# LoRA embedding, relative-position attention and tree feed-forward over 4096 tokens

A Trainium2 kernel in raw Bass, and a series of changes to it. Each change is traced through the code, then its result is given.

The kernel runs three stages over eight groups of 512 tokens, each engine with its own program and its own unrolled or `Fori` group loop. Stage one gathers embeddings, adds the LoRA product, normalises, forms the query, key and value products, and splits queries and keys into three bf16 parts that go to DRAM. Stage two reloads them for attention with relative keys and values and adds the projected result to the residual; stage three evaluates a tree feed-forward. Products pass through the eight banks of `ps`, and many SBUF buffers are doubled by group parity or by step. Nothing orders the engines but counted semaphores, most of whose awaited values grow with the group number `g`.

## The inputs

The reference program's inputs, by name, type and shape:

~~~text
x: int32 [16, 256]
L0_tok_weight: float32 [50257, 256]
L0_tok_lora_A: float32 [50257, 8]
L0_tok_lora_B: float32 [8, 256]
L0_attn_Wattn: float32 [256, 768]
L0_attn_battn: float32 [768]
L0_attn_Wproj: float32 [256, 256]
L0_attn_bproj: float32 [256]
L0_attn_embk: float32 [256, 16]
L0_attn_embv: float32 [256, 16]
L0_ffn_W_in: float32 [2040, 256]
L0_ffn_b_in: float32 [2040]
L0_ffn_W_out: float32 [256, 2040]
~~~

## The kernel

This version passes the check below. Parts that the changes do not touch are left out, as marked.

~~~python
import math
import numpy as np
import concourse.bass as bass
from concourse import mybir
from contextlib import ExitStack
F32 = mybir.dt.float32
BF16 = mybir.dt.bfloat16
F32R = mybir.dt.float32r
U32 = mybir.dt.uint32
ALU = mybir.AluOpType
ACT = mybir.ActivationFunctionType
AX = mybir.AxisListType
P = 128
BATCH, T, C, H = 16, 256, 256, 16
HD = C // H
TOK = BATCH * T
G = 8
GT = TOK // G
TILES = GT // P
GB = GT // T
BH = GB * H
CM = C // P
RANK = 8
LORA_SCALE = 8 / math.sqrt(RANK)
QK_SCALE = 1 / math.sqrt(HD)
EPS = 1e-5
PAR, DEPTH = 8, 7
WT = 2 * PAR
Q_PARTS = (0, 0, 1, 1, 0, 2)
K_PARTS = (0, 1, 0, 1, 2, 0)
KS = len(Q_PARTS) * HD
MASK = -1e30
SPAN = T + P
BLOCK = 8
JC = 16
QT = T // 4
def need(eng, sem, count):
    if not (isinstance(count, int) and count <= 0):
        eng.wait_ge(sem, count)
def apart(eng, waits_done):
    eng.sem_inc(waits_done, 1)
def deep_groups(eng, prologue, body):
    prologue()
    body(0, 0, 0)
    body(1, 0, 1)
    with eng.Fori(0, 2) as i:
        body(i * 2 + 2, i + 1, 0)
        body(i * 2 + 3, i + 1, 1)
    body(6, 3, 0)
    body(7, 3, 1)
def beyond(g):
    return isinstance(g, int) and g >= G
def last(g):
    return isinstance(g, int) and g == G - 1
def first(g):
    return isinstance(g, int) and g == 0
def groups(eng, prologue, body, epilogue):
    prologue()
    body(0, 0, 0)
    with eng.Fori(0, 3) as i:
        body(i * 2 + 1, i, 1)
        body(i * 2 + 2, i + 1, 0)
    epilogue(G - 1, G // 2 - 1, 1)
def tower_kernel(nc, idx, tok_w, lora_a, lora_b, wattn, battn, vbias, wproj, bproj, embk_rev, embv_pad,
                 w_in, b_in, w_out, ident_in, tree_in, thr_in, out):
    ctx = ExitStack()
    with ctx:
        def sb(name, shape, dt=F32):
            return ctx.enter_context(nc.sbuf_tensor(name, shape, dt))
        def sem(name):
            return ctx.enter_context(nc.semaphore(name))
        def two(name):
            return [sem(f"{name}{n}") for n in range(2)]
        h_d = nc.dram_tensor("h_d", (TOK, C), F32, kind="Internal").ap()
        h2_d = nc.dram_tensor("h2_d", (TOK, C), F32, kind="Internal").ap()
        v_d = nc.dram_tensor("v_d", (TOK, C), F32, kind="Internal").ap()
        qk_d = nc.dram_tensor("qk_d", (2, 3, C, TOK), BF16, kind="Internal").ap()
        y1_d = nc.dram_tensor("y1_d", (C, TOK), F32, kind="Internal").ap()
        y2_d = nc.dram_tensor("y2_d", (C, TOK), F32, kind="Internal").ap()
        ps = ctx.enter_context(nc.psum_tensor("ps", [P, 8, 512], F32))
        def rows(dram, g):
            return dram[bass.ds(g * GT, GT), :].rearrange("(i p) c -> p i c", p=P)
# ... lines 83 to 87 left out
        CONSTS = 16 * 5
# ... lines 89 to 93 left out
        def sb1(name, shape, dt=F32):
            return stage1.enter_context(nc.sbuf_tensor(name, shape, dt))
# ... lines 96 to 122 left out
        LN_LINKS = 7
        def layer_norm(dve, call, src, st, mvt, lnt, dst, variance, std, done, chain, between=lambda: None):
            n = [call * LN_LINKS]
            def link(ins):
                n[0] = n[0] + 1
                ins.then_inc(chain, 1)
                dve.wait_ge(chain, n[0])
            for i in range(TILES):
                ins = nc.vector.bn_stats(st[:, i, :], src[:, i, :])
            link(ins)
            apart(dve, dve_waited)
            for i in range(TILES):
                ins = nc.vector.bn_aggr(mvt[:, i, :], st[:, i, :])
            link(ins)
            nc.vector.tensor_scalar(lnt[:, 0, :], mvt[:, :, 1], EPS, None, ALU.add).then_inc(variance, 1)
            between()
            dve.wait_ge(std, call + 1)
            link(nc.vector.reciprocal(lnt[:, 2, :], lnt[:, 1, :]))
            link(nc.vector.tensor_tensor(lnt[:, 3, :], lnt[:, 2, :], lnt[:, 2, :], ALU.mult))
            link(nc.vector.tensor_tensor(lnt[:, 3, :], lnt[:, 3, :], lnt[:, 0, :], ALU.mult))
            link(nc.vector.tensor_scalar(lnt[:, 3, :], lnt[:, 3, :], -0.5, 1.5, ALU.mult, ALU.add))
            link(nc.vector.tensor_tensor(lnt[:, 2, :], lnt[:, 2, :], lnt[:, 3, :], ALU.mult))
            for i in range(TILES):
                ins = nc.vector.tensor_scalar(dst[:, i, :], src[:, i, :], mvt[:, i, 0:1], lnt[:, 2, i:i + 1],
                                              ALU.subtract, ALU.mult)
            link_last = ins
            link_last.then_inc(done, 1)
        stage1.close()
        stage2 = ExitStack()
        def sb2(name, shape, dt=F32):
            return stage2.enter_context(nc.sbuf_tensor(name, shape, dt))
# ... lines 154 to 185 left out
        A_USES = SPAN // JC
        ROUND_AT = 21
# ... lines 188 to 190 left out
        A_ORDER = [n for c in range(4) for n in range(c, A_USES, 4)]
        A_AT = {6 + k: k for k in range(A_USES)}
        BACK_AT, YT_AT, PROJ_AT = (22, 23), (25, 26), (28, 30)
        COPIES = [0 if x < 4 or x >= BH - 3 else 1 for x in range(BH)]
        def copied(g, x):
            if x < 0:
                return copied(g - 1, x + BH)
            e = COPIES[x]
            return pt_copied[e], COPIES.count(e) * g + COPIES[:x + 1].count(e)
        def a_bank(g, k):
            return k % 2 if first(g) else 1
        def y2_bank(g, c):
            return 1 if last(g) and c % 2 == 1 else 7
        def tail_bank(g):
            return 0 if last(g) else 7
        def lagged(g, par, s, lag):
            if s >= lag:
                return [] if beyond(g) else [(g, par, s - lag)]
            return [] if first(g) else [(g - 1, 1 - par, s - lag + BH)]
        stage2.close()
        stage3 = ExitStack()
        def sb3(name, shape, dt=F32):
            return stage3.enter_context(nc.sbuf_tensor(name, shape, dt))
        wo_hi = sb3("wo_hi", [P, WT, C], F32R)
        raw = ExitStack()
        wi = raw.enter_context(nc.sbuf_tensor("wi", [P, CM, WT * P], F32))
        wo = raw.enter_context(nc.sbuf_tensor("wo", [P, WT, C], F32))
# ... lines 218 to 248 left out
        TAIL_BACK_AT, TAIL_YT_AT, TAIL_PROJ_AT = (2, 3), (4, 5), (6, 7)
        block = ctx.enter_context(nc.Block())
        def start_q(eng, g, par):
            for n, p in enumerate(Q_PARTS):
                src = qk_d[0, p, :, bass.ds(g * GT, GT)].rearrange("(h d) t -> d h t", d=HD)
                dst = q_stack[par][n * HD:(n + 1) * HD, :, :]
                eng.dma_start(dst.rearrange("d (h b) t -> d h (b t)", h=H), src).then_inc(q_loaded[par], 16)
        def start_v(eng, g, par):
            eng.dma_start(v_in[par][:], rows(v_d, g)).then_inc(v_loaded[par], 16)
        def start_k(eng, g, part):
            for n, p in enumerate(K_PARTS):
                src = qk_d[1, p, part * C // 2:(part + 1) * C // 2, bass.ds(g * GT, GT)].rearrange("(h d) t -> d h t", d=HD)
                dst = k_stack[n * HD:(n + 1) * HD, part * BH // 2:(part + 1) * BH // 2, :]
                eng.dma_start(dst.rearrange("d (h b) t -> d h (b t)", h=H // 2), src).then_inc(k_loaded[part], 16)
        @block.sync
        def _(sp):
            sp.dma_start(idx_sb[:], idx).then_inc(idx_loaded, 16)
            sp.dma_start(ident[:], ident_in).then_inc(consts, 16)
            sp.dma_start(small[:, 0:6], battn).then_inc(consts, 16)
            sp.dma_start(small[:, 8:8 + WT], b_in).then_inc(consts, 16)
            sp.dma_start(small[:, 24:26], thr_in).then_inc(consts, 16)
            sp.dma_start(lb[:], lora_b).then_inc(consts, 16)
            sp.dma_start(wa[:], wattn.rearrange("(m p) n -> p m n", p=P)).then_inc(w_loaded, 16)
            sp.dma_start(vb[:], vbias.to_broadcast([P, C])).then_inc(w_loaded, 16)
            def store_h(g, half, par):
                sp.wait_ge(h_made, g + 1)
                apart(sp, sp_waited)
                sp.dma_start(rows(h_d, g), h_new[par][:]).then_inc(h_stored[par], 16)
            def store_qkv(g, half, par):
                for u in range(4):
                    sp.wait_ge(qk_part3, 4 * g + u + 1)
                    apart(sp, sp_waited)
                    dst = qk_d[u // 2, :, (u % 2) * P:(u % 2 + 1) * P, bass.ds(g * GT, GT)]
                    sp.dma_start(dst.rearrange("n p t -> p n t"), parts[u][:]).then_inc(parts_stored[u], 16)
                sp.wait_ge(v_copied, 2 * (g + 1))
                apart(sp, sp_waited)
                sp.dma_start(rows(v_d, g), v_out[par][:]).then_inc(v_stored[par], 16)
            def body1(g, half, par):
                if not beyond(g + 2):
                    store_h(g + 2, half + 1, par)
                if last(g):
                    for s in parts_stored:
                        sp.wait_ge(s, 16)
                    sp.wait_ge(v_stored[0], 16)
                    start_q(sp, 0, 0)
                    start_v(sp, 0, 0)
                    start_k(sp, 0, 0)
                    start_k(sp, 0, 1)
                store_qkv(g, half, par)
            def load_q(g, par, half):
# ... lines 299 to 303 left out
                start_v(sp, g, par)
            def load_k(g, part):
                sp.wait_ge(att1_full, BH * (g - 1) + BH // 2 * (part + 1))
                apart(sp, sp_waited)
                start_k(sp, g, part)
            def first1():
                store_h(0, 0, 0)
                store_h(1, 0, 1)
# ... lines 312 to 320 left out
            def store_y(g):
                sp.wait_ge(y1_copied, 4 * (g + 1))
                apart(sp, sp_waited)
                for q in range(4):
                    dst = y1_d.rearrange("(a q d) t -> q d a t", q=4, d=HD)[q][:, :, bass.ds(g * GT, GT)]
                    sp.dma_start(dst, y1s[32 * q:32 * q + HD, :, :]).then_inc(y1_stored, 16)
                sp.wait_ge(y2_copied, 4 * (g + 1))
                apart(sp, sp_waited)
                for q in range(4):
                    for b in range(GB):
                        dst = y2_d.rearrange("(h d) t -> d h t", d=HD)[:, :, bass.ds(g * GT + b * T + q * QT, QT)]
                        src = y2s[32 * q:32 * q + HD, :, :].rearrange("p (h b) t -> p b h t", b=GB)[:, b]
                        sp.dma_start(dst, src).then_inc(y2_stored, 16)
                sp.wait_ge(y1_stored, 64 * (g + 1))
                apart(sp, sp_waited)
                need(sp, h2_stored, 16 * g)
                apart(sp, sp_waited)
                sp.dma_start(y1c[:], y1_d[:, bass.ds(g * GT, GT)].rearrange("(m p) t -> p m t", p=P)).then_inc(yc_loaded, 16)
                sp.wait_ge(y2_stored, 128 * (g + 1))
                apart(sp, sp_waited)
                sp.dma_start(y2c[:], y2_d[:, bass.ds(g * GT, GT)].rearrange("(m p) t -> p m t", p=P)).then_inc(yc_loaded, 16)
            def load_h1(g):
                sp.wait_ge(y_back, 2 * (g + 1))
                apart(sp, sp_waited)
                sp.dma_start(hin, rows(h_d, g)).then_inc(h_loaded, 16)
            def load_h(g, par):
                if first(g):
                    sp.wait_ge(y1_full, 4 * (G - 1))
                    sp.wait_ge(h2_stored, 16)
                elif isinstance(g, int) and g == 1:
                    sp.wait_ge(y1_full, 4 * G)
                need(sp, out_ready, g - 1)
                apart(sp, sp_waited)
                sp.dma_start(h3[par][:], rows(h2_d, g)).then_inc(h3_loaded[par], 16)
            def store_h2(g):
                sp.wait_ge(h2_ready, 2 * (g + 1))
                apart(sp, sp_waited)
                sp.dma_start(rows(h2_d, g), hin).then_inc(h2_stored, 16)
            def body2(g, half, par):
                load_q(g + 1, 1 - par, half + par)
                if not first(g):
                    load_k(g, 1)
                    store_y(g - 1)
                load_k(g + 1, 0)
                if not first(g):
                    load_h1(g - 1)
                    store_h2(g - 1)
            def last2(g, half, par):
                load_k(g, 1)
                store_y(g - 1)
                sp.wait_ge(y2_full, 4 * (G - 1))
                sp.dma_start(wi[:], w_in.rearrange("(m p) n -> p m n", p=P)).then_inc(w3_loaded, 16)
                sp.dma_start(wo[:], w_out.rearrange("(m p) n -> p m n", p=P)).then_inc(w3_loaded, 16)
                load_h(0, 0)
                load_h1(g - 1)
                store_h2(g - 1)
                store_y(g)
            groups(sp, lambda: None, body2, last2)
            def store(g, half, par):
                sp.wait_ge(out_ready, g + 1)
                apart(sp, sp_waited)
                sp.dma_start(rows(out, g), o3[par][:]).then_inc(out_stored[par], 16)
            def body3(g, half, par):
                if first(g):
                    load_h(1, 1)
                    load_h1(G - 1)
                    store_h2(G - 1)
                    sp.wait_ge(h2_stored, 16 * G)
                else:
                    load_h(g + 1, 1 - par)
                store(g, half, par)
            groups(sp, lambda: None, body3, store)
            for s in out_stored:
                sp.wait_ge(s, 16 * G // 2)
        @block.gpsimd
        def _(pool):
            pool.wait_ge(idx_loaded, 16)
            def gather(g, half, par):
                need(pool, h_made, g - 1)
                apart(pool, pool_waited)
                nc.gpsimd.tensor_copy(idx_g[par][:], idx_sb[:, bass.ds(g * TILES, TILES)]).then_inc(idx_ready, 1)
                pool.wait_ge(idx_ready, g + 1)
                apart(pool, pool_waited)
                for i in range(TILES):
                    off = bass.IndirectOffsetOnAxis(ap=idx_g[par][:, i:i + 1].bitcast(U32), axis=0)
                    pool.indirect_dma_start(staged[par][:, i, :], None, tok_w, off).then_inc(gathered[par], 16)
                    pool.indirect_dma_start(staged_a[par][:, i, :], None, lora_a, off).then_inc(gathered[par], 16)
            gather(0, 0, 0)
            gather(1, 0, 1)
            with pool.Fori(0, 3) as i:
                gather(i * 2 + 2, i + 1, 0)
                gather(i * 2 + 3, i + 1, 1)
            pool.wait_ge(gathered[1], 32 * TILES * G // 2)
            for n in range(2):
                nc.gpsimd.memset(q_stack[n][KS:KS + 1, :, :], 1.0).then_inc(ones_ready, 1)
            nc.gpsimd.memset(r_stack[0:KS, T:SPAN], 0.0).then_inc(ones_ready, 1)
            nc.gpsimd.memset(r_stack[KS:KS + 1, 0:T], 0.0).then_inc(ones_ready, 1)
            nc.gpsimd.memset(r_stack[KS:KS + 1, T:SPAN], MASK).then_inc(ones_ready, 1)
            pool.wait_ge(ek_split, 1)
            for n, part in enumerate(K_PARTS):
                pool.dma_start(r_stack[n * HD:(n + 1) * HD, 0:T], ekp[:, part, :]).then_inc(ek_stacked, 16)
            def tail(g):
                pool.wait_ge(yc_loaded, 32 * (g + 1))
                nc.gpsimd.tensor_tensor(y1c[:], y1c[:], y2c[:], ALU.add).then_inc(y_summed, 1)
                pool.wait_ge(h_loaded, 16 * (g + 1))
                for a in range(2):
                    pool.wait_ge(proj_ready, 2 * g + a + 1)
                    rows_a = slice(2 * a, 2 * a + 2)
                    nc.gpsimd.tensor_tensor(hin[:, rows_a], hin[:, rows_a], yn[:, rows_a], ALU.add).then_inc(h2_ready, 1)
            tail(0)
            with pool.Fori(0, 3) as i:
                tail(i * 2 + 1)
                tail(i * 2 + 2)
            tail(G - 1)
        @block.scalar
        def _(act):
            def copy_at(g):
                act.wait_ge(a_transposed, g + 1)
                nc.scalar.activation(at[:], ps[0:RANK, 0, :], ACT.Copy).then_inc(at_copied, 1)
            def root1(g):
                act.wait_ge(var_ready, g + 1)
                nc.scalar.activation(ln[:, 1, :], ln[:, 0, :], ACT.Sqrt).then_inc(std_ready, 1)
            def round_xt(g, par):
                act.wait_ge(x_transposed, g + 1)
                nc.scalar.activation(xt_hi[par][:], ps[:, 3:5, :], ACT.Copy).then_inc(xt_rounded, 1)
            def back1(g, u0, u1):
                for u in range(u0, u1):
                    act.wait_ge(qk_full, 4 * g + u + 1)
                    need(act, qk_part3, 4 * g + u - 3)
                    need(act, parts_stored[u], 16 * g)
                    bias = small[:, u:u + 1] if u < 2 else small[:, 4 + u:5 + u]
                    for dst in (x32[u][:], parts[u][:, 0, :]):
                        ins = nc.scalar.activation(dst, ps[:, 5 + u % 2, :], ACT.Identity, bias=bias,
                                                   scale=1.0 if u < 2 else QK_SCALE)
                    ins.then_inc(qk_copied, 1)
            def first1():
                copy_at(0)
                root1(0)
                copy_at(1)
                round_xt(0, 0)
                root1(1)
            def body1(g, half, par):
                if not beyond(g + 1):
                    round_xt(g + 1, 1 - par)
                if not beyond(g + 2):
                    copy_at(g + 2)
                back1(g, 0, 2)
                if not beyond(g + 2):
                    root1(g + 2)
                back1(g, 2, 4)
            act.wait_ge(consts, CONSTS)
            act.wait_ge(kb_ready, 1)
            act.wait_ge(w_loaded, 32)
            nc.scalar.activation(wa_hi[:], wa[:], ACT.Copy).then_inc(wa_rounded, 1)
            deep_groups(act, first1, body1)
            def copy_att2(g, half, par, k):
                n = A_ORDER[k]
                if k % (A_USES // 4) == 0:
                    need(act, y2_full, 4 * (g - 2) + n + 1)
                act.wait_ge(att2_full, A_USES * g + k + 1)
                nc.scalar.activation(att[par][:, :, n * JC:(n + 1) * JC],
                                     ps[:, a_bank(g, k), :].rearrange("p (j x) -> p x j", x=BH), ACT.Copy).then_inc(att2_copied, 1)
            def exps(g, half, par, x):
                act.wait_ge(max_ready, BH * g + x + 1)
                need(act, pt_full, BH * g + x - 1)
                sc, pr = ps[:, 2 + x % 2, :], probs[x % 2]
                h, b = x // GB, x % GB
                nc.scalar.activation(pr[:, 0:P], sc[:, 0:P], ACT.Exp, bias=neg_max[:, x, 0:1],
                                     accum_out=sums[par][:, h, b, 0:1])
                nc.scalar.activation(pr[:, P:SPAN], sc[:, P:SPAN], ACT.Exp, bias=neg_max[:, x, 1:2],
                                     accum_out=sums[par][:, h, b, 1:2]).then_inc(exp_done, 1)
            def copy_pt(g, half, par, x):
                act.wait_ge(pt_full, BH * g + x + 1)
                nc.scalar.activation(att[par][:, x, :], ps[:, 4 + x % 2, 0:SPAN], ACT.Copy).then_inc(pt_copied[0], 1)
            def copy_y1(g, nb):
                act.wait_ge(y1_full, 4 * g + nb + 1)
                need(act, y1_stored, 64 * g)
                nc.scalar.activation(y1s[:, nb, :], ps[:, 6, :], ACT.Copy).then_inc(y1_copied, 1)
            def tail_yt(g, m):
                act.wait_ge(yt_full, 2 * g + m + 1)
                nc.scalar.activation(yt[:, m, :], ps[:, tail_bank(g), :], ACT.Copy).then_inc(yt_copied, 1)
            def y1_done(g, s):
                if s >= 13 and (s - 13) % BLOCK == 0:
                    copy_y1(g, (s - 13) // BLOCK)
                if s == 5 and not first(g):
                    copy_y1(g - 1, 3)
            def pairs(g, par, s):
                for gg, pp, x in lagged(g, par, s, 2):
                    exps(gg, 0, pp, x)
                for gg, pp, x in lagged(g, par, s, 3):
                    if COPIES[x] == 0:
                        copy_pt(gg, 0, pp, x)
            def attention(g, half, par, following):
                for s in range(BH):
                    if not first(g) and s - 1 in YT_AT:
                        tail_yt(g - 1, YT_AT.index(s - 1))
                    y1_done(g, s)
# ... lines 518 to 524 left out
            def first2():
                for s, count in ((qk_full, 4 * G), (v_copied, 2 * G), (xt_ready, G), (h_stored[0], 8 * G), (h_stored[1], 8 * G)):
                    act.wait_ge(s, count)
                for n in range(A_USES):
                    copy_att2(0, 0, 0, n)
                act.wait_ge(stage1_done, 1)
            def last2(g, half, par):
                attention(g, half, par, False)
                for s in range(5):
                    pairs(g + 1, 1 - par, s)
                copy_y1(g, 3)
                act.wait_ge(w_split, PAR)
                act.dma_start(treef[:], tree_in).then_inc(tree_loaded, 16)
            def round_w(p):
                cols = slice(2 * P * p, 2 * P * (p + 1))
                nc.scalar.activation(wi_hi[:, :, cols], wi[:, :, cols], ACT.Copy)
                nc.scalar.activation(wo_hi[:, 2 * p:2 * p + 2, :], wo[:, 2 * p:2 * p + 2, :], ACT.Copy).then_inc(w_hi, 1)
            groups(act, first2, lambda g, half, par: attention(g, half, par, True), last2)
            def root3(g):
                act.wait_ge(var3, g + 1)
                nc.scalar.activation(ln3[:, 1, :], ln3[:, 0, :], ACT.Sqrt).then_inc(std3, 1)
            def copy_x3(g, par):
                act.wait_ge(x3_transposed, g + 1)
                nc.scalar.activation(x_hi[par][:], ps[:, 0:2, :], ACT.Copy).then_inc(x_rounded, 1)
            def silus(g, p):
                for m in range(2):
                    if m == 0:
                        act.wait_ge(dec_ready, PAR * g + p + 1)
                    else:
                        act.wait_ge(logit_full, WT * g + 2 * p + 2)
                    need(act, masked_ready, WT * g + 2 * (p - 2) + m + 1)
                    nc.scalar.activation(acts[p % 2][m][:], ps[:, 2 + m, :], ACT.Silu,
                                         bias=small[:, 8 + 2 * p + m:9 + 2 * p + m]).then_inc(acts_ready, 1)
            def high(g, p):
                for m in range(2):
                    act.wait_ge(masked_ready, WT * g + 2 * p + m + 1)
                    need(act, ffn_full, PAR * g + p - 1)
                    nc.scalar.activation(m_hi[p % 2][m][:], masked[p % 2][m][:], ACT.Copy).then_inc(hi_ready, 1)
            def first3():
                root3(0)
                copy_x3(0, 0)
            def trees(g, half, par, following):
                for p in range(PAR + 1):
                    if first(g) and p in TAIL_YT_AT:
                        tail_yt(G - 1, TAIL_YT_AT.index(p))
                    if p < PAR:
# ... lines 571 to 575 left out
                    if p == 7 and following:
                        copy_x3(g + 1, 1 - par)
            groups(act, first3, lambda g, half, par: trees(g, half, par, True),
                   lambda g, half, par: trees(g, half, par, False))
        @block.vector
        def _(dve):
            nc.vector.memset(ps[:, 6:8, :], 0.0).then_inc(psum_clear, 1)
            dve.wait_ge(consts, CONSTS)
            nc.vector.tensor_scalar(small[:, 6:8], small[:, 2:4], QK_SCALE, None, ALU.mult).then_inc(kb_ready, 1)
            dve.wait_ge(ek_loaded, 16)
            links = [0]
            def link(ins):
                links[0] += 1
                ins.then_inc(ek_chain, 1)
                dve.wait_ge(ek_chain, links[0])
            link(nc.vector.tensor_copy(ekp[:, 0, :], ek[:, 0, :]))
            link(nc.vector.tensor_tensor(ek[:, 1, :], ek[:, 0, :], ekp[:, 0, :], ALU.subtract))
            link(nc.vector.tensor_copy(ekp[:, 1, :], ek[:, 1, :]))
            nc.vector.tensor_tensor(ekp[:, 2, :], ek[:, 1, :], ekp[:, 1, :], ALU.subtract).then_inc(ek_split, 1)
            def front1(g, half, par, between=lambda: None):
                dve.wait_ge(gathered[par], 32 * TILES * (half + 1))
                dve.wait_ge(lora_ready, g + 1)
                need(dve, h_stored[par], 16 * half)
                for m in range(2):
                    ins = nc.vector.scalar_tensor_tensor(
                        h_new[par][:, 2 * m:2 * m + 2, :], ps[:, 1 + m, :].rearrange("p (i c) -> p i c", i=2), LORA_SCALE,
                        staged[par][:, 2 * m:2 * m + 2, :], ALU.mult, ALU.add)
                ins.then_inc(h_made, 1)
                dve.wait_ge(h_made, g + 1)
                need(dve, x_transposed, g)
                layer_norm(dve, g, h_new[par], stats, mv, ln, xn, var_ready, std_ready, xn_ready, dve_chain,
                           between)
            def back1(g, half, par, u0, u1):
                for u in range(u0, u1):
                    dve.wait_ge(qk_copied, 4 * g + u + 1)
                    nc.vector.tensor_tensor(rest[u % 2][:], x32[u][:], parts[u][:, 0, :], ALU.subtract).then_inc(qk_rest, 1)
                    dve.wait_ge(qk_rest, 4 * g + u + 1)
                    nc.vector.tensor_copy(parts[u][:, 1, :], rest[u % 2][:]).then_inc(qk_part2, 1)
                    dve.wait_ge(qk_part2, 4 * g + u + 1)
                    nc.vector.tensor_tensor(parts[u][:, 2, :], rest[u % 2][:], parts[u][:, 1, :], ALU.subtract).then_inc(qk_part3, 1)
            def low_xt(g, par):
                dve.wait_ge(xt_rounded, g + 1)
                nc.vector.tensor_tensor(xt_lo[par][:], ps[:, 3:5, :], xt_hi[par][:].bitcast(F32), ALU.subtract).then_inc(xt_ready, 1)
            def back1_v(g, half, par, m):
                dve.wait_ge(v_full, 2 * g + m + 1)
                nc.vector.tensor_tensor(v_out[par][:, 2 * m:2 * m + 2, :], ps[:, 7, :].rearrange("p (i c) -> p i c", i=2),
                                            vb[:, :].unsqueeze(1).to_broadcast([P, 2, C]), ALU.add).then_inc(v_copied, 1)
            def first1():
                front1(0, 0, 0)
                dve.wait_ge(wa_rounded, 1)
                nc.vector.tensor_tensor(wa_lo[:], wa[:], wa_hi[:].bitcast(F32), ALU.subtract).then_inc(wa_split, 1)
                low_xt(0, 0)
                front1(1, 0, 1)
            def body1(g, half, par):
                if not beyond(g + 1):
                    low_xt(g + 1, 1 - par)
                back1_v(g, half, par, 0)
                back1(g, half, par, 0, 1)
                if not beyond(g + 2):
                    front1(g + 2, half + 1, par, lambda: back1(g, half, par, 1, 2))
                else:
                    back1(g, half, par, 1, 2)
                back1_v(g, half, par, 1)
                back1(g, half, par, 2, 4)
                if not beyond(g + 1):
                    need(dve, v_stored[1 - par], 16 * (half + par))
            dve.wait_ge(w_loaded, 32)
            dve.wait_ge(psum_clear, 1)
            deep_groups(dve, first1, body1)
            def add(g, half, par, x):
                dve.wait_ge(att1_full, BH * g + x + 1)
                if x == 0:
                    dve.wait_ge(att2_copied, A_USES * (g + 1))
                row = att[par][:, x, :]
                nc.vector.tensor_tensor(row, ps[:, 0, 0:SPAN], row, ALU.add).then_inc(scores_ready, 1)
            def maxima(g, half, par, x):
                dve.wait_ge(st_full, BH * g + x + 1)
                nc.vector.tensor_reduce(neg_max[:, x, :], ps[:, 2 + x % 2, 0:SPAN].rearrange("p (n s) -> p n s", n=3),
                                        AX.X, ALU.max, negate=True).then_inc(maxes, 1)
                dve.wait_ge(maxes, BH * g + x + 1)
                nc.vector.tensor_tensor(neg_max[:, x, 1:2], neg_max[:, x, 1:2], neg_max[:, x, 2:3], ALU.min).then_inc(max_ready, 1)
            def copy_pt(g, half, par, x):
                dve.wait_ge(pt_full, BH * g + x + 1)
                nc.vector.tensor_copy(att[par][:, x, :], ps[:, 4 + x % 2, 0:SPAN]).then_inc(pt_copied[1], 1)
            def copy_y2(g, c):
                dve.wait_ge(y2_full, 4 * g + c + 1)
                need(dve, y2_stored, 128 * g)
                nc.vector.tensor_copy(y2s[:, :, c * JC:(c + 1) * JC],
                                      ps[:, y2_bank(g, c), :].rearrange("p (j x) -> p x j", x=BH)).then_inc(y2_copied, 1)
# ... lines 665 to 677 left out
            def tail_proj(g, a):
                dve.wait_ge(proj_full, 2 * g + a + 1)
                nc.vector.tensor_tensor(yn[:, 2 * a:2 * a + 2, :], ps[:, tail_bank(g), :].rearrange("p (i c) -> p i c", i=2),
                                        bp[:, :].unsqueeze(1).to_broadcast([P, 2, C]), ALU.add).then_inc(proj_ready, 1)
            def pairs(g, par, s):
                for gg, pp, x in lagged(g, par, s, 1):
                    maxima(gg, 0, pp, x)
                for gg, pp, x in lagged(g, par, s, 3):
                    if COPIES[x] == 1:
                        copy_pt(gg, 0, pp, x)
            def attention(g, half, par):
                for s in range(BH):
                    if not first(g):
                        if s - 1 in BACK_AT:
                            tail_norm(g - 1, 1 - par, BACK_AT.index(s - 1))
# ... lines 693 to 698 left out
            def last2(g, half, par):
                attention(g, half, par)
                for s in range(5):
                    pairs(g + 1, 1 - par, s)
                for p in range(PAR):
                    cols = slice(2 * P * p, 2 * P * (p + 1))
                    dve.wait_ge(w_hi, p + 1)
                    nc.vector.tensor_tensor(wi_lo[:, :, cols], wi[:, :, cols], wi_hi[:, :, cols].bitcast(F32), ALU.subtract)
                    nc.vector.tensor_tensor(wo_lo[:, 2 * p:2 * p + 2, :], wo[:, 2 * p:2 * p + 2, :],
                                            wo_hi[:, 2 * p:2 * p + 2, :].bitcast(F32), ALU.subtract).then_inc(w_split, 1)
                    if p % 2 == 1:
                        copy_y2(g, p // 2)
            dve.wait_ge(w2_loaded, 48)
            groups(dve, lambda: None, attention, last2)
            def front3(g, half, par):
                dve.wait_ge(h3_loaded[par], 16 * (half + 1))
                need(dve, x3_transposed, g)
                layer_norm(dve, g, h3[par], stats3, mv3, ln3, xn3, var3, std3, xn3_ready, chain3)
            def decide(g, p):
                dve.wait_ge(logit_full, WT * g + 2 * p + 1)
                need(dve, reach_full, WT * g + 2 * (p - 1))
                b = small[:, 8 + 2 * p:9 + 2 * p]
                nc.vector.tensor_scalar(dec[p % 2][:], ps[:, 2, :], b, 0.0, ALU.add, ALU.is_gt).then_inc(dec_ready, 1)
# ... lines 722 to 728 left out
            def low(g, p):
                for m in range(2):
                    dve.wait_ge(hi_ready, WT * g + 2 * p + m + 1)
                    need(dve, ffn_full, PAR * g + p - 1)
                    nc.vector.tensor_tensor(m_lo[p % 2][m][:], masked[p % 2][m][:], m_hi[p % 2][m][:].bitcast(F32),
                                            ALU.subtract).then_inc(lo_ready, 1)
            def low_x3(g, par):
                dve.wait_ge(x_rounded, g + 1)
                nc.vector.tensor_tensor(x_lo[par][:], ps[:, 0:2, :], x_hi[par][:].bitcast(F32), ALU.subtract).then_inc(xt3_ready, 1)
            def finish(g, half, par):
                dve.wait_ge(ffn_full, PAR * (g + 1))
                for m in range(2):
                    ins = nc.vector.tensor_tensor(o3[par][:, 2 * m:2 * m + 2, :], ps[:, 6 + m, :].rearrange("p (i c) -> p i c", i=2),
                                                  h3[par][:, 2 * m:2 * m + 2, :], ALU.add)
                ins.then_inc(out_ready, 1)
# ... lines 744 to 762 left out
            def first3():
                dve.wait_ge(w_split, PAR)
                front3(0, 0, 0)
                low_x3(0, 0)
                dve.wait_ge(tree_loaded, 16)
                nc.vector.tensor_copy(tree[:], treef[:]).then_inc(tree_ready, 1)
            groups(dve, first3, lambda g, half, par: trees(g, half, par, True),
                   lambda g, half, par: trees(g, half, par, False))
        @block.tensor
        def _(pe):
            pe.wait_ge(consts, CONSTS)
            pe.wait_ge(w_loaded, 32)
            def front1_a(g, half, par):
                pe.wait_ge(gathered[par], 32 * TILES * (half + 1))
                need(pe, at_copied, g)
                need(pe, lora_ready, g)
                for i in range(TILES):
                    ins = nc.tensor.transpose(ps[0:RANK, 0, i * P:(i + 1) * P], staged_a[par][:, i, :], ident[:])
                ins.then_inc(a_transposed, 1)
            def front1_lora(g):
                pe.wait_ge(at_copied, g + 1)
                need(pe, h_made, g)
                for i in range(TILES):
                    ins = nc.tensor.matmul(ps[:, 1 + i // 2, (i % 2) * C:(i % 2 + 1) * C], at[:, i * P:(i + 1) * P],
                                           lb[:], start=True, stop=True)
                ins.then_inc(lora_ready, 1)
            def front1_x(g, half, par):
# ... lines 790 to 794 left out
                ins.then_inc(x_transposed, 1)
            def qk(g, half, par, u0, u1):
                for u in range(u0, u1):
                    need(pe, qk_copied, 4 * g + u - 1)
                    terms = [(a, b, m) for m in range(CM) for a, b in ((wa_hi, xt_hi), (wa_lo, xt_hi), (wa_hi, xt_lo))]
                    for n, (a, b, m) in enumerate(terms):
                        ins = nc.tensor.matmul(ps[:, 5 + u % 2, :], a[:, m, u * P:(u + 1) * P], b[par][:, m, :],
                                               start=(n == 0), stop=(n == len(terms) - 1))
                    ins.then_inc(qk_full, 1)
            def value(g, half, par, a):
                need(pe, v_copied, 2 * g + a)
                terms = [(x, w, m) for m in range(CM) for x, w in ((xt_hi, wa_hi), (xt_hi, wa_lo), (xt_lo, wa_hi))]
                for i in range(2):
                    t = 2 * a + i
                    for n, (x, w, m) in enumerate(terms):
                        ins = nc.tensor.matmul(ps[:, 7, i * C:(i + 1) * C], x[par][:, m, t * P:(t + 1) * P],
                                               w[:, m, 2 * C:3 * C], start=(n == 0), stop=(n == len(terms) - 1))
                ins.then_inc(v_full, 1)
            def first1():
                front1_a(0, 0, 0)
                front1_lora(0)
                front1_a(1, 0, 1)
                front1_x(0, 0, 0)
                front1_lora(1)
                pe.wait_ge(wa_split, 1)
            def body1(g, half, par):
                if not beyond(g + 1):
                    front1_x(g + 1, half + par, 1 - par)
                if not beyond(g + 2):
                    front1_a(g + 2, half + 1, par)
                pe.wait_ge(xt_ready, g + 1)
                value(g, half, par, 0)
                qk(g, half, par, 0, 1)
                if not beyond(g + 2):
                    front1_lora(g + 2)
                qk(g, half, par, 1, 2)
                value(g, half, par, 1)
                qk(g, half, par, 2, 4)
            pe.wait_ge(psum_clear, 1)
            deep_groups(pe, first1, body1)
            def relative_keys(g, half, par, k):
                if k == 0:
                    pe.wait_ge(q_loaded[par], 16 * len(Q_PARTS) * (half + 1))
                if first(g):
                    need(pe, att2_copied, k - 1)
                else:
                    pe.wait_ge(att2_copied, A_USES * g + k)
                for j in range(JC):
                    col = A_ORDER[k] * JC + j
                    u = col if col < T else col - T
                    t = col if col < T else col - P
                    ins = nc.tensor.matmul(ps[:, a_bank(g, k), j * BH:(j + 1) * BH], r_stack[:, T - 1 - u:T - 1 - u + P],
                                           q_stack[par][:, :, t], start=True, stop=True)
                ins.then_inc(att2_full, 1)
            def keys(g, half, par, x):
                if x % (BH // 2) == 0:
                    pe.wait_ge(k_loaded[x // (BH // 2)], 16 * len(K_PARTS) * (g + 1))
                if first(g) and x == 0:
                    pe.wait_ge(att2_copied, A_USES)
                need(pe, scores_ready, BH * g + x)
# ... lines 855 to 863 left out
            def to_columns(g, half, par, x):
                pe.wait_ge(exp_done, BH * g + x + 1)
                if x >= 2 or not first(g):
                    pe.wait_ge(*copied(g, x - 2))
                for n in range(3):
# ... lines 869 to 885 left out
            def relative_values(g, par, j0, j1):
                for n in range(j0, j1):
# ... lines 888 to 892 left out
                    elif j == 0:
                        pe.wait_ge(y2_copied, 4 * g + c - (1 if last(g) else 0))
                    for q in range(4):
                        t = q * QT + n
# ... lines 897 to 951 left out
            def first2():
                for n in range(A_USES):
                    relative_keys(0, 0, 0, n)
            def last2(g, half, par):
                attention(g, half, par, False)
                for s in range(5):
                    for lag, step in ((1, to_rows), (3, to_columns), (5, values)):
                        for gg, pp, x in lagged(g + 1, 1 - par, s, lag):
                            if gg == g:
                                step(g, None, par, x)
                relative_values(g, par, 0, 4 * JC)
# ... lines 963 to 1035 left out
def kernel(x, L0_tok_weight, L0_tok_lora_A, L0_tok_lora_B, L0_attn_Wattn, L0_attn_battn, L0_attn_Wproj,
# ... lines 1037 to 1039 left out
    def by_tile(a):
        a = a.reshape(PAR, 2 * P - 1, -1)
        gap = np.zeros((PAR, 1, a.shape[2]), a.dtype)
        return np.concatenate([a[:, :P - 1], gap, a[:, P - 1:]], axis=1).reshape(WT * P, -1)
# ... lines 1044 to 1067 left out
    args = [nc.dram_tensor(k, v.shape, mybir.dt.from_np(v.dtype), kind="ExternalInput").ap() for k, v in arrays.items()]
    out = nc.dram_tensor("out", (TOK, C), F32, kind="ExternalOutput").ap()
# ... lines 1070 to 1073 left out
~~~

## The check

Each version is built for the chip and then run in the instruction-level simulator with its race detector on. The run must end, and the outputs must be finite and agree with the reference within bounds. A version can fail by a data race (a PSUM bank conflict among them), a semaphore race, a deadlock, NaN or inf, wrong values, a read of memory that it has not written, or a refusal by the build. The simulator fills memory that was never written with NaN and refuses most reads of bytes that still belong to an earlier tile.

## Change 1, to the kernel above

~~~diff
--- before.py
+++ after.py
@@ -823,13 +823,12 @@
                 if not beyond(g + 2):
                     front1_a(g + 2, half + 1, par)
                 pe.wait_ge(xt_ready, g + 1)
+                qk(g, half, par, 0, 1)
                 value(g, half, par, 0)
-                qk(g, half, par, 0, 1)
                 if not beyond(g + 2):
                     front1_lora(g + 2)
-                qk(g, half, par, 1, 2)
+                qk(g, half, par, 1, 4)
                 value(g, half, par, 1)
-                qk(g, half, par, 2, 4)
             pe.wait_ge(psum_clear, 1)
             deep_groups(pe, first1, body1)
             def relative_keys(g, half, par, k):
~~~

In `body1` on the tensor engine, the first `qk` call now precedes `value(g, half, par, 0)`, and `value(g, half, par, 1)` follows all four `qk` products. Two things are to be checked: whether the tensor, scalar and vector engines meet their `qk_copied`, `v_full` and `qk_part3` waits without a cycle, and whether `value` overwrites bank 7 of `ps` only after `back1_v` has read it.

The tensor engine now runs step 0, `value(g, half, par, 0)`, `front1_lora(g + 2)`, steps 1 to 3, then `value(g, half, par, 1)`. At step `u`, `need(pe, qk_copied, 4 * g + u - 1)` asks for group `g`'s copy 0 at `u` = 2 and copy 1 at `u` = 3. The scalar engine makes both in `back1(g, 0, 2)`, ahead of `root1(g + 2)`, with `qk_part3` needs of 4g - 3 and 4g - 2, which belong to group g - 1. On the vector engine, `front1` raises `var_ready` before its `between`, and from other engines `between` awaits only `qk_copied` 4g + 2. `back1_v` for `m` = 1 awaits `v_full` 2g + 2, behind step 3, which needs nothing later than copy 1. The waits close no cycle.

Bank 7 is read by `back1_v`, which raises `v_copied` twice a group. `need(pe, v_copied, 2 * g + a)` asks 2g, the second read of group g - 1, then 2g + 1, the first read of group `g`. Each overwrite therefore follows the read of what it replaces.

Verdict: it passes the check.

Result: the version passed the check.

## Change 2, to the kernel above

~~~diff
--- before.py
+++ after.py
@@ -443,16 +443,18 @@
             def round_xt(g, par):
                 act.wait_ge(x_transposed, g + 1)
                 nc.scalar.activation(xt_hi[par][:], ps[:, 3:5, :], ACT.Copy).then_inc(xt_rounded, 1)
-            def back1(g, u0, u1):
-                for u in range(u0, u1):
-                    act.wait_ge(qk_full, 4 * g + u + 1)
-                    need(act, qk_part3, 4 * g + u - 3)
-                    need(act, parts_stored[u], 16 * g)
-                    bias = small[:, u:u + 1] if u < 2 else small[:, 4 + u:5 + u]
-                    for dst in (x32[u][:], parts[u][:, 0, :]):
-                        ins = nc.scalar.activation(dst, ps[:, 5 + u % 2, :], ACT.Identity, bias=bias,
-                                                   scale=1.0 if u < 2 else QK_SCALE)
-                    ins.then_inc(qk_copied, 1)
+            def copy_qk(g, u):
+                act.wait_ge(qk_full, 4 * g + u + 1)
+                need(act, qk_part3, 4 * g + u - 3)
+                need(act, parts_stored[u], 16 * g)
+                bias = small[:, u:u + 1] if u < 2 else small[:, 4 + u:5 + u]
+                for dst in (x32[u][:], parts[u][:, 0, :]):
+                    ins = nc.scalar.activation(dst, ps[:, 5 + u % 2, :], ACT.Identity, bias=bias,
+                                               scale=1.0 if u < 2 else QK_SCALE)
+                ins.then_inc(qk_copied, 1)
+            def second_part(g, u):
+                act.wait_ge(qk_rest, 4 * g + u + 1)
+                nc.scalar.activation(parts[u][:, 1, :], rest[u % 2][:], ACT.Copy).then_inc(qk_part2, 1)
             def first1():
                 copy_at(0)
                 root1(0)
@@ -464,10 +466,15 @@
                     round_xt(g + 1, 1 - par)
                 if not beyond(g + 2):
                     copy_at(g + 2)
-                back1(g, 0, 2)
+                copy_qk(g, 0)
+                second_part(g, 0)
+                copy_qk(g, 1)
                 if not beyond(g + 2):
                     root1(g + 2)
-                back1(g, 2, 4)
+                second_part(g, 1)
+                for u in range(2, 4):
+                    copy_qk(g, u)
+                    second_part(g, u)
             act.wait_ge(consts, CONSTS)
             act.wait_ge(kb_ready, 1)
             act.wait_ge(w_loaded, 32)
@@ -605,14 +612,12 @@
                 need(dve, x_transposed, g)
                 layer_norm(dve, g, h_new[par], stats, mv, ln, xn, var_ready, std_ready, xn_ready, dve_chain,
                            between)
-            def back1(g, half, par, u0, u1):
-                for u in range(u0, u1):
-                    dve.wait_ge(qk_copied, 4 * g + u + 1)
-                    nc.vector.tensor_tensor(rest[u % 2][:], x32[u][:], parts[u][:, 0, :], ALU.subtract).then_inc(qk_rest, 1)
-                    dve.wait_ge(qk_rest, 4 * g + u + 1)
-                    nc.vector.tensor_copy(parts[u][:, 1, :], rest[u % 2][:]).then_inc(qk_part2, 1)
-                    dve.wait_ge(qk_part2, 4 * g + u + 1)
-                    nc.vector.tensor_tensor(parts[u][:, 2, :], rest[u % 2][:], parts[u][:, 1, :], ALU.subtract).then_inc(qk_part3, 1)
+            def rest_of(g, u):
+                dve.wait_ge(qk_copied, 4 * g + u + 1)
+                nc.vector.tensor_tensor(rest[u % 2][:], x32[u][:], parts[u][:, 0, :], ALU.subtract).then_inc(qk_rest, 1)
+            def third_part(g, u):
+                dve.wait_ge(qk_part2, 4 * g + u + 1)
+                nc.vector.tensor_tensor(parts[u][:, 2, :], rest[u % 2][:], parts[u][:, 1, :], ALU.subtract).then_inc(qk_part3, 1)
             def low_xt(g, par):
                 dve.wait_ge(xt_rounded, g + 1)
                 nc.vector.tensor_tensor(xt_lo[par][:], ps[:, 3:5, :], xt_hi[par][:].bitcast(F32), ALU.subtract).then_inc(xt_ready, 1)
@@ -621,22 +626,29 @@
                 nc.vector.tensor_tensor(v_out[par][:, 2 * m:2 * m + 2, :], ps[:, 7, :].rearrange("p (i c) -> p i c", i=2),
                                             vb[:, :].unsqueeze(1).to_broadcast([P, 2, C]), ALU.add).then_inc(v_copied, 1)
             def first1():
-                front1(0, 0, 0)
                 dve.wait_ge(wa_rounded, 1)
                 nc.vector.tensor_tensor(wa_lo[:], wa[:], wa_hi[:].bitcast(F32), ALU.subtract).then_inc(wa_split, 1)
+                front1(0, 0, 0)
                 low_xt(0, 0)
                 front1(1, 0, 1)
             def body1(g, half, par):
                 if not beyond(g + 1):
                     low_xt(g + 1, 1 - par)
                 back1_v(g, half, par, 0)
-                back1(g, half, par, 0, 1)
+                rest_of(g, 0)
+                def between():
+                    third_part(g, 0)
+                    rest_of(g, 1)
                 if not beyond(g + 2):
-                    front1(g + 2, half + 1, par, lambda: back1(g, half, par, 1, 2))
+                    front1(g + 2, half + 1, par, between)
                 else:
-                    back1(g, half, par, 1, 2)
+                    between()
+                third_part(g, 1)
                 back1_v(g, half, par, 1)
-                back1(g, half, par, 2, 4)
+                rest_of(g, 2)
+                rest_of(g, 3)
+                third_part(g, 2)
+                third_part(g, 3)
                 if not beyond(g + 1):
                     need(dve, v_stored[1 - par], 16 * (half + par))
             dve.wait_ge(w_loaded, 32)
~~~

The copy into `parts[u][:, 1, :]` moves from the vector to the scalar engine, `back1` is split into smaller steps on both, and `wa_lo` is computed before `front1(0, 0, 0)`. Two things are to be checked: whether every `rest_of` write to `rest[u % 2]` is ordered after the `third_part` read two steps earlier, and whether the `qk_rest`, `qk_part2` and `std_ready` waits form no cycle.

`rest_of(1, 0)` writes `rest[0]`, which `third_part(0, 2)` reads while raising `qk_part3` to 3. The write awaits `qk_copied` 5, raised by `copy_qk(1, 0)`, which itself awaited `qk_part3` 1 and `parts_stored[0]` 16. The newest vector step the scalar engine has awaited by then is `qk_rest` 4, in `second_part(0, 3)`. That is `rest_of(0, 3)`, which stands before `third_part(0, 2)` in `body1`. In between, `back1_v` awaits `v_full` 3, which reaches back to `v_copied` 2, raised before `rest_of(0, 2)`.

No awaited count covers the read, so the write of `rest[0]` races with it. On a chip the vector queue is strict FIFO and three vector instructions stand between the two, so the order may well hold there; the simulator's rule asks for an awaited count.

At the second place, `var_ready` rises before `between`. `rest_of(g, 1)` needs `copy_qk(g, 1)`, which precedes `root1(g + 2)`; then `std_ready` arrives, and `second_part(g, 1)` finds `qk_rest` 4g + 2 and supplies `third_part(g, 1)`. There is no cycle.

Verdict: it fails with a data race.

Result: the version failed with a data race.

~~~text
RaceCondition: Single-core race (core 0)
WRITE(rest0) without proper synchronization with prior op READ(rest0) which is DVE instruction #78, but this WRITE is only synchronized with DVE instructions through #77.
Prior Instruction I-3089 : DVE TensorTensor wait:S[qk_part2]>=3 out=[dt.bfloat16@parts2_set+1024:[[1536, 128], [1, 512]]] in=[dt.float32@rest0_set:[[512, 128], [1, 512]], dt.bfloat16@parts2_set+512:[[1536, 128], [1, 512]]] op=AluOpType.subtract  update:S[qk_part3]++1
Current Instruction I-3097 : DVE TensorTensor wait:S[qk_copied]>=5 out=[dt.float32@rest0_set:[[512, 128], [1, 512]]] in=[dt.float32@x32_0_set:[[512, 128], [1, 512]], dt.bfloat16@parts0_set:[[1536, 128], [1, 512]]] op=AluOpType.subtract  update:S[qk_rest]++1
~~~

## Change 3, on top of change 1

~~~diff
--- before.py
+++ after.py
@@ -443,16 +443,18 @@
             def round_xt(g, par):
                 act.wait_ge(x_transposed, g + 1)
                 nc.scalar.activation(xt_hi[par][:], ps[:, 3:5, :], ACT.Copy).then_inc(xt_rounded, 1)
-            def back1(g, u0, u1):
-                for u in range(u0, u1):
-                    act.wait_ge(qk_full, 4 * g + u + 1)
-                    need(act, qk_part3, 4 * g + u - 3)
-                    need(act, parts_stored[u], 16 * g)
-                    bias = small[:, u:u + 1] if u < 2 else small[:, 4 + u:5 + u]
-                    for dst in (x32[u][:], parts[u][:, 0, :]):
-                        ins = nc.scalar.activation(dst, ps[:, 5 + u % 2, :], ACT.Identity, bias=bias,
-                                                   scale=1.0 if u < 2 else QK_SCALE)
-                    ins.then_inc(qk_copied, 1)
+            def copy_qk(g, u):
+                act.wait_ge(qk_full, 4 * g + u + 1)
+                need(act, qk_part3, 4 * g + u - 3)
+                need(act, parts_stored[u], 16 * g)
+                bias = small[:, u:u + 1] if u < 2 else small[:, 4 + u:5 + u]
+                for dst in (x32[u][:], parts[u][:, 0, :]):
+                    ins = nc.scalar.activation(dst, ps[:, 5 + u % 2, :], ACT.Identity, bias=bias,
+                                               scale=1.0 if u < 2 else QK_SCALE)
+                ins.then_inc(qk_copied, 1)
+            def second_part(g, u):
+                act.wait_ge(qk_rest, 4 * g + u + 1)
+                nc.scalar.activation(parts[u][:, 1, :], rest[u % 2][:], ACT.Copy).then_inc(qk_part2, 1)
             def first1():
                 copy_at(0)
                 root1(0)
@@ -464,10 +466,16 @@
                     round_xt(g + 1, 1 - par)
                 if not beyond(g + 2):
                     copy_at(g + 2)
-                back1(g, 0, 2)
+                copy_qk(g, 0)
+                second_part(g, 0)
+                copy_qk(g, 1)
                 if not beyond(g + 2):
                     root1(g + 2)
-                back1(g, 2, 4)
+                second_part(g, 1)
+                copy_qk(g, 2)
+                copy_qk(g, 3)
+                second_part(g, 2)
+                second_part(g, 3)
             act.wait_ge(consts, CONSTS)
             act.wait_ge(kb_ready, 1)
             act.wait_ge(w_loaded, 32)
@@ -605,14 +613,13 @@
                 need(dve, x_transposed, g)
                 layer_norm(dve, g, h_new[par], stats, mv, ln, xn, var_ready, std_ready, xn_ready, dve_chain,
                            between)
-            def back1(g, half, par, u0, u1):
-                for u in range(u0, u1):
-                    dve.wait_ge(qk_copied, 4 * g + u + 1)
-                    nc.vector.tensor_tensor(rest[u % 2][:], x32[u][:], parts[u][:, 0, :], ALU.subtract).then_inc(qk_rest, 1)
-                    dve.wait_ge(qk_rest, 4 * g + u + 1)
-                    nc.vector.tensor_copy(parts[u][:, 1, :], rest[u % 2][:]).then_inc(qk_part2, 1)
-                    dve.wait_ge(qk_part2, 4 * g + u + 1)
-                    nc.vector.tensor_tensor(parts[u][:, 2, :], rest[u % 2][:], parts[u][:, 1, :], ALU.subtract).then_inc(qk_part3, 1)
+            def rest_of(g, u):
+                dve.wait_ge(qk_copied, 4 * g + u + 1)
+                need(dve, qk_part3, 4 * g + u - 1)
+                nc.vector.tensor_tensor(rest[u % 2][:], x32[u][:], parts[u][:, 0, :], ALU.subtract).then_inc(qk_rest, 1)
+            def third_part(g, u):
+                dve.wait_ge(qk_part2, 4 * g + u + 1)
+                nc.vector.tensor_tensor(parts[u][:, 2, :], rest[u % 2][:], parts[u][:, 1, :], ALU.subtract).then_inc(qk_part3, 1)
             def low_xt(g, par):
                 dve.wait_ge(xt_rounded, g + 1)
                 nc.vector.tensor_tensor(xt_lo[par][:], ps[:, 3:5, :], xt_hi[par][:].bitcast(F32), ALU.subtract).then_inc(xt_ready, 1)
@@ -621,22 +628,29 @@
                 nc.vector.tensor_tensor(v_out[par][:, 2 * m:2 * m + 2, :], ps[:, 7, :].rearrange("p (i c) -> p i c", i=2),
                                             vb[:, :].unsqueeze(1).to_broadcast([P, 2, C]), ALU.add).then_inc(v_copied, 1)
             def first1():
-                front1(0, 0, 0)
                 dve.wait_ge(wa_rounded, 1)
                 nc.vector.tensor_tensor(wa_lo[:], wa[:], wa_hi[:].bitcast(F32), ALU.subtract).then_inc(wa_split, 1)
+                front1(0, 0, 0)
                 low_xt(0, 0)
                 front1(1, 0, 1)
             def body1(g, half, par):
                 if not beyond(g + 1):
                     low_xt(g + 1, 1 - par)
+                rest_of(g, 0)
                 back1_v(g, half, par, 0)
-                back1(g, half, par, 0, 1)
+                def between():
+                    third_part(g, 0)
+                    rest_of(g, 1)
                 if not beyond(g + 2):
-                    front1(g + 2, half + 1, par, lambda: back1(g, half, par, 1, 2))
+                    front1(g + 2, half + 1, par, between)
                 else:
-                    back1(g, half, par, 1, 2)
+                    between()
+                third_part(g, 1)
+                rest_of(g, 2)
+                rest_of(g, 3)
                 back1_v(g, half, par, 1)
-                back1(g, half, par, 2, 4)
+                third_part(g, 2)
+                third_part(g, 3)
                 if not beyond(g + 1):
                     need(dve, v_stored[1 - par], 16 * (half + par))
             dve.wait_ge(w_loaded, 32)
~~~

The second part moves to the scalar engine, where `copy_qk(g, 3)` precedes `second_part(g, 2)`; the vector steps are split and reordered, and `rest_of` gains a `qk_part3` wait. Two things are to be checked: whether that wait orders each write of `rest[u % 2]` after its last reads, and whether the three engines' new orders around `value`, `back1_v` and `rest_of` leave no circular wait.

Step n = 4g + u writes `rest[u % 2]`, last used by step n - 2. Its new line `need(dve, qk_part3, 4 * g + u - 1)` awaits n - 1, the count `third_part` raises at step n - 2. That `third_part` had awaited `qk_part2` n - 1, raised by the scalar read in `second_part` of the same step. Both readers are finished before the write; steps 0 and 1 have no earlier reader and skip the wait.

On the tensor engine step 0 precedes `value(g, half, par, 0)`, which matches `rest_of(g, 0)` ahead of the first `back1_v`. `front1` then finds `lora_ready` g + 3; inside it `third_part(g, 0)` needs `second_part(g, 0)`, and `rest_of(g, 1)` needs `copy_qk(g, 1)`, both ahead of `root1(g + 2)`. Next, `rest_of(g, 2)` and `rest_of(g, 3)` need copies 2 and 3, adjacent on the scalar engine, and `qk_part3` 4g + 1 and 4g + 2, raised by `third_part` steps 0 and 1. The second `back1_v` awaits `v_full` 2g + 2, whose `value` follows step 3 and needs `v_copied` 2g + 1 from the first. Every wait points to an earlier step, so no circle forms.

Verdict: it passes the check.

Result: the version passed the check.

## Change 4, to the kernel above

~~~diff
--- before.py
+++ after.py
@@ -365,29 +365,27 @@
                 if not first(g):
                     load_h1(g - 1)
                     store_h2(g - 1)
+                load_k(g + 1, 1)
             def last2(g, half, par):
-                load_k(g, 1)
                 store_y(g - 1)
                 sp.wait_ge(y2_full, 4 * (G - 1))
                 sp.dma_start(wi[:], w_in.rearrange("(m p) n -> p m n", p=P)).then_inc(w3_loaded, 16)
                 sp.dma_start(wo[:], w_out.rearrange("(m p) n -> p m n", p=P)).then_inc(w3_loaded, 16)
-                load_h(0, 0)
                 load_h1(g - 1)
                 store_h2(g - 1)
                 store_y(g)
+                load_h1(g)
+                sp.dma_start(treef[:], tree_in).then_inc(tree_loaded, 16)
+                load_h(0, 0)
+                store_h2(g)
             groups(sp, lambda: None, body2, last2)
+            sp.wait_ge(h2_stored, 16 * G)
             def store(g, half, par):
                 sp.wait_ge(out_ready, g + 1)
                 apart(sp, sp_waited)
                 sp.dma_start(rows(out, g), o3[par][:]).then_inc(out_stored[par], 16)
             def body3(g, half, par):
-                if first(g):
-                    load_h(1, 1)
-                    load_h1(G - 1)
-                    store_h2(G - 1)
-                    sp.wait_ge(h2_stored, 16 * G)
-                else:
-                    load_h(g + 1, 1 - par)
+                load_h(g + 1, 1 - par)
                 store(g, half, par)
             groups(sp, lambda: None, body3, store)
             for s in out_stored:
@@ -416,6 +414,13 @@
             nc.gpsimd.memset(r_stack[0:KS, T:SPAN], 0.0).then_inc(ones_ready, 1)
             nc.gpsimd.memset(r_stack[KS:KS + 1, 0:T], 0.0).then_inc(ones_ready, 1)
             nc.gpsimd.memset(r_stack[KS:KS + 1, T:SPAN], MASK).then_inc(ones_ready, 1)
+            for s in parts_stored:
+                pool.wait_ge(s, 16)
+            pool.wait_ge(v_stored[0], 16)
+            start_q(pool, 0, 0)
+            start_v(pool, 0, 0)
+            start_k(pool, 0, 0)
+            start_k(pool, 0, 1)
             pool.wait_ge(ek_split, 1)
             for n, part in enumerate(K_PARTS):
                 pool.dma_start(r_stack[n * HD:(n + 1) * HD, 0:T], ekp[:, part, :]).then_inc(ek_stacked, 16)
~~~

The gpsimd program issues group 0's `start_q`, `start_v` and `start_k`, and the sync program reorders its `load_k`, `load_h`, `load_h1` and `store_h2` calls and gains a `treef` transfer. Two things are to be checked: whether `y_back` can reach the count `load_h1(g)` awaits in `last2` before `load_h(0, 0)` is issued, and whether counts on `q_loaded`, `v_loaded` and `k_loaded` still identify the group that has landed.

`last2` now calls `load_h1(g)` with g = 7 ahead of `load_h(0, 0)`, and that call awaits `y_back` at 2 * 8 = 16. The lines that raise `y_back` are not printed, and both calls stand behind `body2` for groups 0 to 6, so the operand loads of group 0 are met first.

Those loads are issued twice. The gpsimd program gains `start_q(pool, 0, 0)`, while `body1` on the sync engine keeps `start_q(sp, 0, 0)` under `if last(g):`. Each makes six copies into `q_stack[0]`, behind the same waits: every `parts_stored` at 16 and `v_stored[0]` at 16. Neither waits on `q_loaded[0]` in between. The Trainium skill's DMA page says only an awaited completion semaphore orders two transfers, so two queues write the same bytes unordered: a data race.

The counts break as well. `q_loaded[0]` rises by 192 for group 0 instead of 96. `relative_keys` awaits 96 for group 0, which three copies from each queue can supply, and 192 for group 2, which the duplicates supply. The race comes first, at the writes themselves.

Verdict: it fails with a data race.

Result: the version failed with a data race.

~~~text
RaceCondition: Single-core race (core 0)
WRITE(q_stack0) without proper synchronization with prior op WRITE(q_stack0) that updates q_loaded0 to 16, but this WRITE only waited on q_loaded0 >= 0. Both are SDMA packets (numbered per (queue, engine) ring, over the whole run, in the order their producers registered them): prior is packets on SWDGE queue 0 (qPoolDynamic) engines 0,1,2,3,4,5,6,7,8,9,10,11,12,13,14,15 (#64 on engine 0); current is packets on HWDGE queue of SP (qSPDynamicHW) engines 0,1,2,3,4,5,6,7,8,9,10,11,12,13,14,15 (#55 on engine 0): different DMA queues, and nothing but a waited semaphore orders packets across queues. R [cut]
[cut]
~~~

## Change 5, on top of change 3

~~~diff
--- before.py
+++ after.py
@@ -472,10 +472,9 @@
                 if not beyond(g + 2):
                     root1(g + 2)
                 second_part(g, 1)
-                copy_qk(g, 2)
-                copy_qk(g, 3)
-                second_part(g, 2)
-                second_part(g, 3)
+                for u in range(2, 4):
+                    copy_qk(g, u)
+                    second_part(g, u)
             act.wait_ge(consts, CONSTS)
             act.wait_ge(kb_ready, 1)
             act.wait_ge(w_loaded, 32)
@@ -628,16 +627,16 @@
                 nc.vector.tensor_tensor(v_out[par][:, 2 * m:2 * m + 2, :], ps[:, 7, :].rearrange("p (i c) -> p i c", i=2),
                                             vb[:, :].unsqueeze(1).to_broadcast([P, 2, C]), ALU.add).then_inc(v_copied, 1)
             def first1():
+                front1(0, 0, 0)
                 dve.wait_ge(wa_rounded, 1)
                 nc.vector.tensor_tensor(wa_lo[:], wa[:], wa_hi[:].bitcast(F32), ALU.subtract).then_inc(wa_split, 1)
-                front1(0, 0, 0)
                 low_xt(0, 0)
                 front1(1, 0, 1)
             def body1(g, half, par):
                 if not beyond(g + 1):
                     low_xt(g + 1, 1 - par)
+                back1_v(g, half, par, 0)
                 rest_of(g, 0)
-                back1_v(g, half, par, 0)
                 def between():
                     third_part(g, 0)
                     rest_of(g, 1)
@@ -646,9 +645,9 @@
                 else:
                     between()
                 third_part(g, 1)
+                back1_v(g, half, par, 1)
                 rest_of(g, 2)
                 rest_of(g, 3)
-                back1_v(g, half, par, 1)
                 third_part(g, 2)
                 third_part(g, 3)
                 if not beyond(g + 1):
@@ -837,12 +836,13 @@
                 if not beyond(g + 2):
                     front1_a(g + 2, half + 1, par)
                 pe.wait_ge(xt_ready, g + 1)
+                value(g, half, par, 0)
                 qk(g, half, par, 0, 1)
-                value(g, half, par, 0)
                 if not beyond(g + 2):
                     front1_lora(g + 2)
-                qk(g, half, par, 1, 4)
+                qk(g, half, par, 1, 2)
                 value(g, half, par, 1)
+                qk(g, half, par, 2, 4)
             pe.wait_ge(psum_clear, 1)
             deep_groups(pe, first1, body1)
             def relative_keys(g, half, par, k):
~~~

The tensor order in `body1`, the places of `back1_v` and the `wa_lo` subtraction, and the scalar pairing of `copy_qk` with `second_part` change; both `rest_of` calls still precede the last two `third_part` calls. Two things are to be checked: whether `rest_of(g, 3)` can get its `qk_copied` count with `copy_qk(g, 3)` behind `second_part(g, 2)`, and whether `rest[u % 2]` is rewritten only after its readers finish.

`rest_of(g, 3)` awaits `qk_copied` 4g + 4, raised by `copy_qk(g, 3)`. On the scalar engine that copy now stands behind `second_part(g, 2)`, which awaits `qk_rest` 4g + 3. `rest_of(g, 2)` raises it and precedes `rest_of(g, 3)` on the vector engine; `second_part(g, 2)` needs no `third_part` of its own step. The copy also awaits `qk_part3` 4g and `parts_stored[3]` 16g, both of group g - 1, and `qk_full` 4g + 4, which comes from tensor step 3, which needs `qk_copied` 4g + 2. Ahead of that step, `value` for `a` = 1 needs `v_copied` 2g + 1, raised by the first `back1_v`, and the second `back1_v` precedes `rest_of(g, 2)`. The count therefore arrives.

For `rest[u % 2]`, `need(dve, qk_part3, 4 * g + u - 1)` stays in `rest_of`. At u = 2 it awaits 4g + 1, raised by `third_part(g, 0)`; at u = 3, 4g + 2 by `third_part(g, 1)`; at the next group's u = 0, 4g + 3 by `third_part(g, 2)`. Each of those had awaited the `qk_part2` of the scalar read of the same buffer. Both readers finish before every rewrite.

Verdict: it passes the check.

Result: the version passed the check.
